# A change to a kernel

A Trainium2 kernel in raw Bass. Each change is traced through the code before it is run; then its result is given, and at the end why.

## The inputs

From the reference program:

~~~python
kernel_name = 'mk_rec_standalone_d1_rec_r8_2739f8'
_drawn_inputs = setup_inputs
def setup_inputs(seed: int=0):
    np.random.seed(seed)
    _w = jnp.asarray
    def _rec_inputs():
        import jax
        import jax.numpy as jnp
        _rk = jax.random.key(seed)
        r_diag_idx = jax.random.randint(jax.random.fold_in(_rk, 1), (2048, 32, 8), 0, 12500, jnp.int32)
        r_proc_idx = jax.random.randint(jax.random.fold_in(_rk, 2), (2048, 32, 8), 0, 12500, jnp.int32)
        return (r_diag_idx, r_proc_idx)
    r_diag_idx, r_proc_idx = _rec_inputs()
    def _L0_rec_setup():
        import jax, jax.numpy as jnp
        import numpy as np
        def _pool(embedding, idx):
            e = embedding[idx]
            return e.mean(axis=2).sum(axis=1)
        def _lstm(x, W_ih, W_hh, b_ih, b_hh):
            H = W_hh.shape[1]
            gx = x @ W_ih.T + (b_ih + b_hh)
            def step(carry, gx_t):
                h, c = carry
                gates = gx_t + h @ W_hh.T
                i, f, g, o = jnp.split(gates, 4)
                i, f, o = (jax.nn.sigmoid(i), jax.nn.sigmoid(f), jax.nn.sigmoid(o))
                g = jnp.tanh(g)
                c = f * c + i * g
                h = o * jnp.tanh(c)
                return ((h, c), h)
            h0 = jnp.zeros((H,), x.dtype)
            c0 = jnp.zeros((H,), x.dtype)
            _, hs = jax.lax.scan(step, (h0, c0), gx)
            return hs
        key = jax.random.key(seed)
        ks = jax.random.split(key, 12)
        T, A, B = (1024, 32, 8)
        V, D = (12500, 128)
        H1, H2, C = (512, 256, 100)
        s = 0.05
        return {'diag_idx': jax.random.randint(ks[0], (T, A, B), 0, V), 'proc_idx': jax.random.randint(ks[1], (T, A, B), 0, V), 'embedding': jax.random.normal(ks[2], (V, D), jnp.float32) * s, 'W_ih': jax.random.normal(ks[3], (4 * H1, 2 * D), jnp.float32) * s, 'W_hh': jax.random.normal(ks[4], (4 * H1, H1), jnp.float32) * s, 'b_ih': jax.random.normal(ks[5], (4 * H1,), jnp.float32) * s, 'b_hh': jax.random.normal(ks[6], (4 * H1,), jnp.float32) * s, 'W1': jax.random.normal(ks[7], (H2, H1), jnp.float32) * s, 'b1': jax.random.normal(ks[8], (H2,), jnp.float32) * s, 'W_out': jax.random.normal(ks[9], (C, H2), jnp.float32) * s, 'b_out': jax.random.normal(ks[10], (C,), jnp.float32) * s}
    _L0_rec_all = _L0_rec_setup()
    _L0_rec_in = {k: v for k, v in _L0_rec_all.items() if k in ('embedding', 'W_ih', 'W_hh', 'b_ih', 'b_hh', 'W1', 'b1', 'W_out', 'b_out')}
    del _L0_rec_all
    return {'r_diag_idx': r_diag_idx, 'r_proc_idx': r_proc_idx, 'L0_rec_embedding': _L0_rec_in['embedding'], 'L0_rec_W_ih': _L0_rec_in['W_ih'], 'L0_rec_W_hh': _L0_rec_in['W_hh'], 'L0_rec_b_ih': _L0_rec_in['b_ih'], 'L0_rec_b_hh': _L0_rec_in['b_hh'], 'L0_rec_W1': _L0_rec_in['W1'], 'L0_rec_b1': _L0_rec_in['b1'], 'L0_rec_W_out': _L0_rec_in['W_out'], 'L0_rec_b_out': _L0_rec_in['b_out']}
def setup_inputs(seed=0):
    import zlib
    import numpy as np
    out = dict(_drawn_inputs(seed))
    spreads = {}
    factors = {}
    for name, (base, spread) in spreads.items():
        noise = np.random.default_rng([zlib.crc32(name.encode()), seed]).standard_normal(out[name].shape)
        drawn = base * np.exp(spread * noise) if base else spread * noise
        out[name] = jnp.asarray(drawn.astype(out[name].dtype))
    for name, factor in factors.items():
        out[name] = (out[name] * factor).astype(out[name].dtype)
    return out
~~~

## The kernel

This version passes the check below. Lines that stand in the diff are not repeated here, as marked.

~~~python
from contextlib import ExitStack
import concourse.bass as bass
from concourse import mybir
ALU = mybir.AluOpType
ACT = mybir.ActivationFunctionType
AX = mybir.AxisListType
F32 = mybir.dt.float32
BF16 = mybir.dt.bfloat16
I32 = mybir.dt.int32
I16 = mybir.dt.int16
P = 128
T = 2048
V, D = 12500, 128
POOLED = 256
MEAN_OVER = 8
HALVES = POOLED // P
ROWS = 2 * T
LO = 128
HI = -(-V // LO)
BLOCK = 128
BLOCKS = ROWS // BLOCK
UNIT = 16
UNITS = BLOCK // UNIT
GROUP = 8
GROUPS = BLOCK // GROUP
CODE = LO + HI
TCHUNKS = 7
THI = HI // TCHUNKS
STAGED = 4
H = 512
G4 = 4 * H
KH = H // P
# ... lines 33 to 43 stand in the diff
        def sb(name, shape, dt):
            return ctx.enter_context(nc.sbuf_tensor(name, shape, dt))
        def sem(name):
            return ctx.enter_context(nc.semaphore(name))
        tparts = sb("tparts", [P, 3 * HI * D], BF16)
        counts = sb("counts", [P, 2 * HI * BLOCK], BF16)
        codes = sb("codes", [P, 2 * UNIT * HALVES * CODE], BF16)
        xT = sb("xT", [P, ROWS], F32)
        whh = sb("whh", [P, KH * G4], F32)
        raw = sb("raw", [P, 2, BLOCK * HALVES], I32)
# ... lines 54 to 67 stand in the diff
        def lo_codes(buf):
            at = buf * UC * CODE
            return codes[:, at:at + UC * LO].rearrange("p (c v) -> p c v", v=LO)
        def hi_codes(buf):
            at = buf * UC * CODE + UC * LO
            return codes[:, at:at + UC * HI].rearrange("p (c v) -> p c v", v=HI)
        SW = THI * D
        late_stage = counts[:, HI * BLOCK:HI * BLOCK + 2 * (TCHUNKS - STAGED) * SW].bitcast(F32)
        def stage(k):
# ... lines 77 to 82 stand in the diff
        bias3 = codes[:, 6 * G4:7 * G4]
        hs = counts[:, 0:2 * KH * T].bitcast(F32).rearrange("p (k c l) -> p k c l", k=KH, c=CH)
        hs_flat = counts[:, 0:2 * KH * T].bitcast(F32).rearrange("p (k t) -> p k t", k=KH)
        rest = tparts[:, :].bitcast(F32)
        taken = [0]
# ... lines 88 to 95 stand in the diff
        diff = carve(2 * P)
        sq = carve(2 * P)
        agree = carve(2 * P)
        agree_row = carve(1)
        redo = carve(1).bitcast(I32)
        w1_sb = carve(KH * H2).rearrange("p (k n) -> p k n", k=KH)
        wo_sb = carve(2 * C).rearrange("p (k n) -> p k n", k=2)
        b1_sb = carve(2)
        bo_sb = carve(C)
        h1 = [carve(2 * 512).rearrange("p (m n) -> p m n", m=2) for _ in range(2)]
        out_sb = carve(T // P * C).rearrange("p (n c) -> p n c", c=C)
# ... lines 107 to 112 stand in the diff
        codes_ready = sem("codes_ready")
        group_full = sem("group_full")
# ... lines 115 to 125 stand in the diff
        bias_zero = sem("bias_zero")
        biassel_zero = sem("biassel_zero")
        bias_split = sem("bias_split")
        zero_state = sem("zero_state")
        seam1 = sem("seam1")
        seam1_set = sem("seam1_set")
        seam2 = sem("seam2")
        compare = sem("compare")
# ... lines 134 to 142 stand in the diff
        y_out = sem("y_out")
        stored = sem("stored")
        class Run:
# ... lines 146 to 157 stand in the diff
                self.hT = sem(name + "_hT")
                self.kept = sem(name + "_kept")
# ... lines 160 to 165 stand in the diff
            def load_raw(b, buf):
                sp.dma_start(raw[:, buf, :], raw_idx[b]).then_inc(raw_in[buf], 16)
            load_raw(0, 0)
            load_raw(1, 1)
            full = table[0:(HI - 1) * LO, :].rearrange("(h l) d -> l h d", l=LO)
            for k in range(TCHUNKS):
                if k < TCHUNKS - 1:
                    sp.dma_start(stage(k).rearrange("p (h d) -> p h d", d=D),
                                 full[:, k * THI:(k + 1) * THI, :]).then_inc(table_in[k], 16)
                else:
                    sp.dma_start(stage(k)[:, 0:(THI - 1) * D].rearrange("p (h d) -> p h d", d=D),
                                 full[:, k * THI:HI - 1, :]).then_inc(table_in[k], 16)
                    sp.wait_ge(tail_zero, 1)
                    sp.dma_start(stage(k)[0:V - (HI - 1) * LO, (THI - 1) * D:THI * D],
                                 table[(HI - 1) * LO:V, :]).then_inc(table_in[k], 16)
            with sp.Fori(0, BLOCKS // 2 - 1) as i:
                for buf in range(2):
                    sp.wait_ge(decoded, i * 4 + 2 * buf + 2)
                    load_raw(2 * i + buf + 2, buf)
            sp.wait_ge(low_done, TCHUNKS)
            sp.dma_start(whh[:, :], w_hh).then_inc(whh_in, 16)
            sp.wait_ge(group_full, BLOCKS * GROUPS)
            sp.dma_start(late[:, 0:2 * G4], w_ih).then_inc(wih_in, 16)
            sp.wait_ge(bias_zero, 1)
            for q in range(3):
                sp.dma_start(bias[32 * q:32 * q + 1, :], b_ih).then_inc(bias_in, 16)
                sp.dma_start(bias[32 * q + 1:32 * q + 2, :], b_hh).then_inc(bias_in, 16)
            sp.wait_ge(x_full, BLOCKS)
            sp.dma_start(w1_sb, w1.rearrange("p (k n) -> p k n", k=KH)).then_inc(head_in, 16)
            sp.dma_start(wo_sb, w_out.rearrange("p (k n) -> p k n", k=2)).then_inc(head_in, 16)
            sp.dma_start(b1_sb, b1).then_inc(head_in, 16)
            sp.dma_start(bo_sb[0:1, :], b_out).then_inc(head_in, 16)
            out_v = out.rearrange("(n p) c -> p n c", p=P)
            for n in range(4):
                sp.wait_ge(y_out, 4 * n + 4)
                sp.dma_start(out_v[:, 4 * n:4 * n + 4, :], out_sb[:, 4 * n:4 * n + 4, :]).then_inc(stored, 16)
            sp.wait_ge(stored, 16 * 4)
        @block.tensor
        def _(pe):
            def histogram(b, u, first_block=False):
                buf = u % 2
                lo, hi = lo_codes(buf), hi_codes(buf)
                pe.wait_ge(codes_ready, b * UNITS + u + 1)
                for g in range(UNIT // GROUP):
                    if not (first_block and u == 0):
                        pe.wait_ge(group_out, b * GROUPS + 2 * u + g - 1)
                    for r in range(GROUP):
                        at = HI * (r % 4)
                        for half in range(HALVES):
                            col = (g * GROUP + r) * HALVES + half
# ... lines 216 to 281 stand in the diff
                        step(r, base + 2 * i + par, par, True)
                for par in range(2):
                    step(r, base + r.steps - 2 + par, par, par == 0)
            def seam(done):
                nc.tensor.matmul(ps[:, S_BANK, 0:P], shift[:, :], c_now, start=True, stop=True)
                nc.tensor.matmul(ps[:, S_BANK, P:2 * P], h_now, shift[:, :], start=True, stop=True).then_inc(done, 1)
            def begin_warm():
                pe.wait_ge(zero_state, 2)
# ... lines 290 to 314 stand in the diff
                        pe.wait_ge(h1_ready, q - 3)
                    for k in range(KH):
                        mm = nc.tensor.matmul(ps[:, q % 4, :], w1_sb[:, k, m * P:(m + 1) * P],
# ... lines 318 to 323 stand in the diff
                    if y >= 2:
                        pe.wait_ge(y_out, y - 1)
                    o = ps[:, 4 + y % 2, 0:C]
                    nc.tensor.matmul(o, ones[0:1, :], bo_sb[0:1, :], start=True, stop=False)
                    for m in range(2):
# ... lines 329 to 349 stand in the diff
                nc.scalar.activation(cnt(par)[:, :, g * GROUP:(g + 1) * GROUP].rearrange("p h (b r) -> p h b r", b=2),
# ... lines 351 to 363 stand in the diff
                for par in range(2):
# ... lines 365 to 381 stand in the diff
                with act.Fori(0, r.steps // 2) as i:
                    for par in range(2):
# ... lines 384 to 394 stand in the diff
                    act.wait_ge(y_full, 4 * (n - 1))
                for m in range(2):
                    q = 2 * n + m
                    act.wait_ge(h1_full, q + 1)
                    nc.scalar.activation(h1[n % 2][:, m, :], ps[:, q % 4, :], ACT.Relu,
                                         bias=b1_sb[:, m:m + 1]).then_inc(h1_ready, 1)
        @block.vector
        def _(dve):
            nc.vector.memset(biassel[:, :], 0.0).then_inc(biassel_zero, 1)
# ... lines 404 to 412 stand in the diff
                low16 = raw[:, buf, :].bitcast(I16).rearrange("p (c e) -> p c e", e=2)[:, :, 0:1]\
                    .to_broadcast([P, BLOCK * HALVES, 2])
                nc.vector.tensor_scalar(lo2[:, :, :], low16, LO - 1, None, ALU.bitwise_and).then_inc(decoded, 1)
                nc.vector.tensor_scalar(hi2[:, :, :], low16, 7, None, ALU.logical_shift_right).then_inc(decoded, 1)
            def one_hot(codes_v, n, pairs, u):
                c = pairs[:, UC * u:UC * u + UC, :].unsqueeze(2).to_broadcast([P, UC, n // 2, 2])
                r = ramp[:, 0:n].rearrange("p (v e) -> p v e", e=2).unsqueeze(1).to_broadcast([P, UC, n // 2, 2])
                return nc.vector.tensor_tensor(codes_v.rearrange("p c (v e) -> p c v e", e=2), c, r, ALU.is_equal)
            def code_block(pair, b, buf, first=False):
                if not first:
                    dve.wait_ge(codes_ready, b * UNITS)
                decode(pair, buf)
                dve.wait_ge(decoded, 2 * b + 2)
                for u in range(UNITS):
                    if not (first and u < 2):
                        dve.wait_ge(group_full, b * GROUPS + 2 * (u - 1))
                    one_hot(lo_codes(u % 2), LO, lo2, u)
                    one_hot(hi_codes(u % 2), HI, hi2, u).then_inc(codes_ready, 1)
            code_block(0, 0, 0, first=True)
            code_block(0, 1, 1)
            with dve.Fori(1, BLOCKS // 2) as i:
                for buf in range(2):
                    code_block(i, 2 * i + buf, buf)
            dve.wait_ge(group_full, BLOCKS * GROUPS)
            nc.vector.memset(bias3, 0.0)
            nc.vector.memset(bias, 0.0).then_inc(bias_zero, 1)
            dve.wait_ge(bias_in, 16 * 6)
            dve.wait_ge(bias_zero, 1)
            done = 0
            for part_n in range(3):
                for q in range(part_n, 3):
                    rows = slice(32 * q, 32 * q + 32)
                    last = nc.vector.tensor_copy(bias3[rows, :], bias[rows, :])
                last.then_inc(bias_split, 1)
                done += 1
                if part_n < 2:
                    dve.wait_ge(bias_split, done)
                    for q in range(part_n + 1, 3):
                        rows = slice(32 * q, 32 * q + 32)
                        last = nc.vector.tensor_tensor(bias[rows, :], bias[rows, :], bias3[rows, :], ALU.subtract)
                    last.then_inc(bias_split, 1)
                    done += 1
                    dve.wait_ge(bias_split, done)
            dve.wait_ge(x_full, BLOCKS)
            nc.vector.memset(hT[0], 0.0).then_inc(zero_state, 1)
# ... lines 458 to 469 stand in the diff
                if r.keep:
                    dve.wait_ge(r.kept, s + 1)
                dve.wait_ge(r.turned, s + 1)
                nc.vector.tensor_copy(hT[1 - par], ps[:, T_BANK, 0:P]).then_inc(r.hT, 1)
            def run(r, base):
# ... lines 475 to 537 stand in the diff
                    .then_inc(r.xs_ready, 1)
            def keep(r, l, par):
                if r.keep:
                    nc.gpsimd.tensor_copy(hs[:, :, :, bass.ds(l, 1)],
                                          hT[1 - par].rearrange("p (k c) -> p k c", k=KH).unsqueeze(3))\
                        .then_inc(r.kept, 1)
            def keep_last(r, l, par):
                if r.keep:
                    h = hT[1 - par].rearrange("p (k c) -> p k c", k=KH).unsqueeze(3)
                    one = ones[:, :].rearrange("p (k c) -> p k c", k=KH).unsqueeze(3)
                    nc.gpsimd.tensor_tensor(hs[:, :, :, l:l + 1], h, one, ALU.mult).then_inc(r.kept, 1)
            def run(r, base):
                for par in range(2):
                    fetch(r, par, par)
                with pool.Fori(0, r.steps // 2 - 1) as i:
                    for par in range(2):
                        pool.wait_ge(r.hT, base + 2 * i + par + 1)
                        fetch(r, 2 * i + par + 2, par)
                        keep(r, 2 * i + par, par)
# ... lines 557 to 572 stand in the diff
    import concourse.bacc as bacc
    from concourse.bass_utils import run_bass_kernel_spmd
    def a(x):
        return np.asarray(x)
    idx = np.stack([a(r_diag_idx), a(r_proc_idx)]).reshape(BLOCKS, BLOCK, HALVES, P).transpose(0, 3, 1, 2)
    order = [2, 0, 1, 3]
    def gates(w):
        return w.reshape(4, NJ, P, -1)[order].transpose(1, 0, 2, 3).reshape(G4, -1)
    def tall(w):
        n = w.shape[0]
        return w.reshape(n, -1, P).transpose(2, 1, 0).reshape(P, -1)
    arrays = {
        "raw_idx": idx.reshape(BLOCKS, P, BLOCK * HALVES),
        "table": a(L0_rec_embedding),
        "w_ih": tall(gates(a(L0_rec_W_ih))),
        "w_hh": tall(gates(a(L0_rec_W_hh))),
        "b_ih": gates(a(L0_rec_b_ih)).reshape(1, G4),
        "b_hh": gates(a(L0_rec_b_hh)).reshape(1, G4),
        "w1": tall(a(L0_rec_W1)),
        "b1": a(L0_rec_b1).reshape(2, P).T,
        "w_out": tall(a(L0_rec_W_out)),
        "b_out": a(L0_rec_b_out).reshape(1, C),
    }
    arrays = {name: np.ascontiguousarray(x) for name, x in arrays.items()}
    nc = bacc.Bacc("TRN2", target_bir_lowering=False, num_devices=1)
    args = [nc.dram_tensor(name, x.shape, mybir.dt.from_np(x.dtype), kind="ExternalInput").ap()
            for name, x in arrays.items()]
    out = nc.dram_tensor("out", (T, C), F32, kind="ExternalOutput").ap()
    lstm_kernel(nc, *args, out)
    got = run_bass_kernel_spmd(nc, [arrays], core_ids=[0])
    return got.results[0]["out"]
~~~

## The check

Each version is built for the chip and then run in the instruction-level simulator with its race detector on. The run must end, and the outputs must be finite and agree with the reference within bounds. A version can fail by a data race, a semaphore race, a deadlock, NaN or inf, wrong values, a read of memory that it has not written, or a refusal by the build. The simulator fills memory that was never written with NaN and refuses most reads of bytes that still belong to an earlier tile.

## Change 1, to the kernel above

~~~diff
--- before.py
+++ after.py
@@ -33,11 +33,11 @@
 NJ = H // P
 CH = 32
 L = T // CH
-WARM = 56
+WARM = 52
 TOL = 2.0 ** -19
 H2 = 256
 C = 100
-SEGMENTS = ((0, 0, 256), (1, 256, 128), (2, 384, 128))
+GIF, OUTG = (0, 0, 384), (1, 384, 128)
 def lstm_kernel(nc, raw_idx, table, w_ih, w_hh, b_ih, b_hh, w1, b1, w_out, b_out, out):
     ctx = ExitStack()
     with ctx:
@@ -54,14 +54,17 @@
         lo2 = sb("lo2", [P, BLOCK * HALVES, 2], I16)
         hi2 = sb("hi2", [P, BLOCK * HALVES, 2], I16)
         ramp = sb("ramp", [P, LO], I16)
-        ramp32 = sb("ramp32", [P, LO], I32)
+        ramp32 = counts[:, 0:2 * LO].bitcast(I32)
         ident = sb("ident", [P, P], F32)
         shift = sb("shift", [P, P], F32)
         biassel = sb("biassel", [P, CH], BF16)
         ones = sb("ones", [P, P], F32)
-        def part(n, hi):
-            at = (n * HI + hi) * D
-            return tparts[:, at:at + D]
+        xparts = sb("xparts", [P, 2, 3 * D], F32)
+        tparts_v = tparts[:, :].rearrange("p (h n d) -> p h n d", n=3, d=D)
+        def parts(hi):
+            return tparts[:, hi * 3 * D:(hi + 1) * 3 * D]
+        def tpart(n, k):
+            return tparts_v[:, k * THI:(k + 1) * THI, n, :]
         def cnt(buf):
             return counts[:, buf * HI * BLOCK:(buf + 1) * HI * BLOCK].rearrange("p (h r) -> p h r", r=BLOCK)
         UC = UNIT * HALVES
@@ -77,6 +80,8 @@
             if k < STAGED:
                 return whh[:, k * SW:(k + 1) * SW]
             return late_stage[:, (k - STAGED) * SW:(k - STAGED + 1) * SW]
+        def stage_v(k):
+            return stage(k).rearrange("p (h d) -> p h d", d=D)
         late = codes[:, :].bitcast(F32)
         wih = late[:, 0:2 * G4].rearrange("p (k n) -> p k n", k=2)
         bias = late[:, 2 * G4:3 * G4]
@@ -88,8 +93,11 @@
         def carve(n):
             taken[0] += n
             return rest[:, taken[0] - n:taken[0]]
-        tanh_g, sig_i, sig_f, sig_o, tanh_c = (carve(P) for _ in range(5))
-        ig, fc, c_now, h_now = (carve(P) for _ in range(4))
+        gc = carve(2 * P)
+        sig_if = carve(2 * P)
+        products = carve(2 * P)
+        tanh_g, c_now = gc[:, 0:P], gc[:, P:2 * P]
+        sig_o, tanh_c, h_now = (carve(P) for _ in range(3))
         hT = [carve(P) for _ in range(2)]
         xs = [carve(2 * CH).rearrange("p (s c) -> p s c", s=2) for _ in range(2)]
         start = carve(2 * P)
@@ -107,6 +115,7 @@
         whh_v = whh[:, :].rearrange("p (k n) -> p k n", k=KH)
         ps = ctx.enter_context(nc.psum_tensor("ps", [P, 8, 512], F32))
         X_BANK = 4
+        XT_BANK = 6
         T_BANK, S_BANK = 6, 7
         raw_in = [sem(f"raw_in{i}") for i in range(2)]
         decoded = sem("decoded")
@@ -115,11 +124,16 @@
         group_out = sem("group_out")
         x_full = sem("x_full")
         x_out = sem("x_out")
+        x_half = sem("x_half")
+        x_summed = sem("x_summed")
+        xT_full = sem("xT_full")
+        xT_out = sem("xT_out")
         table_in = [sem(f"table_in{k}") for k in range(TCHUNKS)]
         tail_zero = sem("tail_zero")
         top_done, mid_done, low_done = sem("top_done"), sem("mid_done"), sem("low_done")
         rest1_done, rest2_done = sem("rest1_done"), sem("rest2_done")
-        consts = sem("consts")
+        ones_set, ident_set, shift_set, biassel_set = (sem(x) for x in ("ones_set", "ident_set", "shift_set",
+                                                                         "biassel_set"))
         ramp_ready = sem("ramp_ready")
         blank = sem("blank")
         whh_in, wih_in, bias_in, head_in = sem("whh_in"), sem("wih_in"), sem("bias_in"), sem("head_in")
@@ -134,9 +148,7 @@
         compare_step = sem("compare_step")
         agree_sum = sem("agree_sum")
         redo_set = sem("redo_set")
-        seam3 = sem("seam3")
-        seam3_set = sem("seam3_set")
-        main_stored = sem("main_stored")
+        restarted = sem("restarted")
         h1_full = sem("h1_full")
         h1_ready = sem("h1_ready")
         y_full = sem("y_full")
@@ -146,12 +158,11 @@
             def __init__(self, name, first, steps, keep):
                 self.first, self.steps, self.keep = first, steps, keep
                 self.xs_ready = sem(name + "_xs_ready")
-                self.full = [sem(f"{name}_full{s}") for s in range(3)]
-                self.gi = sem(name + "_gi")
-                self.f = sem(name + "_f")
+                self.full = [sem(f"{name}_full{s}") for s in range(2)]
+                self.gif = sem(name + "_gif")
                 self.tc = sem(name + "_tc")
                 self.o = sem(name + "_o")
-                self.fc = sem(name + "_fc")
+                self.terms = sem(name + "_terms")
                 self.c = sem(name + "_c")
                 self.h = sem(name + "_h")
                 self.turned = sem(name + "_turned")
@@ -160,6 +171,9 @@
         warm = Run("warm", L - WARM, WARM, False)
         main = Run("main", 0, L, True)
         again = Run("again", 0, L, True)
+        def redo_needed(eng, n):
+            eng.wait_ge(redo_set, n + 1)
+            return eng.If(eng.value_load(redo[0:1, 0:1], min_val=0, max_val=1) > 0)
         block = ctx.enter_context(nc.Block())
         @block.sync
         def _(sp):
@@ -216,66 +230,78 @@
                             mm = nc.tensor.matmul(ps[:, 2 * g + r // 4, at:at + HI], lo[:, col, :], hi[:, col, :],
                                                   start=(half == 0), stop=(half == HALVES - 1))
                     mm.then_inc(group_full, 1)
-            def pool_slice(b, par, u, of):
+            def pool_slice(b, par, u, of, table_waits=False):
                 if u == 0:
                     pe.wait_ge(group_out, b * GROUPS + GROUPS)
                 c = cnt(par)
                 for hi in range(HI * u // of, HI * (u + 1) // of):
-                    for n in range(3):
-                        mm = nc.tensor.matmul(ps[:, X_BANK + par, 0:BLOCK], part(n, hi), c[:, hi, :],
-                                              start=(hi == 0 and n == 0), stop=(hi == HI - 1 and n == 2))
+                    if table_waits and (hi % THI == 0 or hi == HI * u // of):
+                        pe.wait_ge(low_done, hi // THI + 1)
+                    mm = nc.tensor.matmul(ps[:, X_BANK + par, 0:3 * D], c[:, hi, :], parts(hi),
+                                          start=(hi == 0), stop=(hi == HI - 1))
                 if u == of - 1:
                     mm.then_inc(x_full, 1)
+            def turn(b, par):
+                pe.wait_ge(x_summed, b + 1)
+                nc.tensor.transpose(ps[:, XT_BANK, par * BLOCK:(par + 1) * BLOCK], xparts[:, par, 0:D],
+                                    ident[:, :]).then_inc(xT_full, 1)
             for u in range(UNITS):
                 histogram(0, u, first_block=True)
-            pe.wait_ge(low_done, TCHUNKS)
+            pe.wait_ge(ident_set, 1)
+            for u in range(UNITS):
+                histogram(1, u)
+                pool_slice(0, 0, u, UNITS, table_waits=True)
             with pe.Fori(0, BLOCKS // 2 - 1) as i:
                 for par in range(2):
                     for u in range(UNITS):
-                        histogram(2 * i + par + 1, u)
-                        if u == 0 and par == 0:
-                            pe.wait_ge(x_out, 2 * i)
-                        pool_slice(2 * i + par, par, u, UNITS)
-            for u in range(UNITS):
-                histogram(BLOCKS - 1, u)
-                if u == 0:
-                    pe.wait_ge(x_out, BLOCKS - 2)
-                pool_slice(BLOCKS - 2, 0, u, UNITS)
-            pool_slice(BLOCKS - 1, 1, 0, 1)
+                        histogram(2 * i + par + 2, u)
+                        pool_slice(2 * i + par + 1, 1 - par, u, UNITS)
+                        if u == 2:
+                            turn(2 * i + par, par)
+            pool_slice(BLOCKS - 1, 1, 0, 2)
+            turn(BLOCKS - 2, 0)
+            pool_slice(BLOCKS - 1, 1, 1, 2)
+            turn(BLOCKS - 1, 1)
             def quad(j):
                 return slice(CH * j, CH * j + CH)
-            def x_part(r, par, segs):
-                for s, c0, n in segs:
-                    bank = 3 * par + s
+            def bias_part(par, seg):
+                s, c0, n = seg
+                for j in range(NJ):
+                    nc.tensor.matmul(ps[quad(j), 2 * par + s, 0:n], biassel[:, :],
+                                     bias3[:, j * 512 + c0:j * 512 + c0 + n], start=True, stop=False)
+            def x_part(par, seg):
+                s, c0, n = seg
+                for k in range(2):
                     for j in range(NJ):
-                        nc.tensor.matmul(ps[quad(j), bank, 0:n], biassel[:, :],
-                                         bias3[:, j * 512 + c0:j * 512 + c0 + n], start=True, stop=False)
-                    for k in range(2):
-                        for j in range(NJ):
-                            nc.tensor.matmul(ps[quad(j), bank, 0:n], xs[par][:, k, :],
-                                             wih[:, k, j * 512 + c0:j * 512 + c0 + n], start=False, stop=False)
-            def h_part(r, par):
-                for s, c0, n in SEGMENTS:
-                    bank = 3 * par + s
-                    for k in range(KH):
-                        for j in range(NJ):
-                            mm = nc.tensor.matmul(ps[quad(j), bank, 0:n], hT[par][:, CH * k:CH * k + CH],
-                                                  whh_v[:, k, j * 512 + c0:j * 512 + c0 + n],
-                                                  start=False, stop=(k == KH - 1))
-                    mm.then_inc(r.full[s], 1)
+                        nc.tensor.matmul(ps[quad(j), 2 * par + s, 0:n], xs[par][:, k, :],
+                                         wih[:, k, j * 512 + c0:j * 512 + c0 + n], start=False, stop=False)
+            def h_part(r, par, seg):
+                s, c0, n = seg
+                for k in range(KH):
+                    for j in range(NJ):
+                        mm = nc.tensor.matmul(ps[quad(j), 2 * par + s, 0:n], hT[par][:, CH * k:CH * k + CH],
+                                              whh_v[:, k, j * 512 + c0:j * 512 + c0 + n],
+                                              start=False, stop=(k == KH - 1))
+                mm.then_inc(r.full[s], 1)
             def step(r, s, par, more):
-                h_part(r, par)
+                h_part(r, par, GIF)
+                h_part(r, par, OUTG)
                 if more:
+                    bias_part(1 - par, OUTG)
+                    bias_part(1 - par, GIF)
                     pe.wait_ge(r.xs_ready, s + 2)
-                    x_part(r, 1 - par, SEGMENTS[0:1])
+                    x_part(1 - par, OUTG)
                 pe.wait_ge(r.h, s + 1)
                 nc.tensor.transpose(ps[:, T_BANK, 0:P], h_now, ident[:, :]).then_inc(r.turned, 1)
                 if more:
-                    x_part(r, 1 - par, SEGMENTS[1:])
+                    x_part(1 - par, GIF)
                     pe.wait_ge(r.hT, s + 1)
             def run(r, base, begin):
+                bias_part(0, OUTG)
+                bias_part(0, GIF)
                 pe.wait_ge(r.xs_ready, base + 1)
-                x_part(r, 0, SEGMENTS)
+                x_part(0, OUTG)
+                x_part(0, GIF)
                 begin()
                 with pe.Fori(0, r.steps // 2 - 1) as i:
                     for par in range(2):
@@ -290,25 +316,32 @@
                 pe.wait_ge(whh_in, 16)
             pe.wait_ge(wih_in, 16)
             pe.wait_ge(bias_split, 5)
-            pe.wait_ge(consts, 4)
+            pe.wait_ge(biassel_set, 1)
+            pe.wait_ge(shift_set, 1)
             run(warm, 0, begin_warm)
             seam(seam1)
             run(main, 0, lambda: pe.wait_ge(seam1_set, 1))
-            seam(seam2)
-            pe.wait_ge(compare, 1)
-            nc.tensor.matmul(ps[0:1, T_BANK, 0:1], agree_row, ones[:, 0:1], start=True, stop=True)\
-                .then_inc(agree_sum, 1)
-            pe.wait_ge(redo_set, 1)
-            flag = pe.value_load(redo[0:1, 0:1], min_val=0, max_val=1)
-            with pe.If(flag > 0):
-                with pe.Fori(0, CH - 1) as n:
-                    seam(seam3)
-                    pe.wait_ge(seam3_set, n + 1)
-                    run(again, n * L, lambda: None)
-                pe.wait_ge(again.kept, (CH - 1) * L + 2)
+            def vote(n):
+                seam(seam2)
+                pe.wait_ge(compare, n + 1)
+                nc.tensor.matmul(ps[0:1, T_BANK, 0:1], agree_row, ones[:, 0:1], start=True, stop=True)\
+                    .then_inc(agree_sum, 1)
+            vote(0)
             pe.wait_ge(main.kept, L + 2)
+            with redo_needed(pe, 0):
+                pe.wait_ge(restarted, 1)
+                run(again, 0, lambda: None)
+                vote(1)
+                pe.wait_ge(again.kept, L + 2)
+                with redo_needed(pe, 1):
+                    with pe.Fori(1, CH - 1) as n:
+                        seam(seam2)
+                        pe.wait_ge(restarted, n + 1)
+                        run(again, n * L, lambda: None)
+                    pe.wait_ge(again.kept, (CH - 1) * L + 2)
+                pe.nop()
             pe.wait_ge(head_in, 64)
-            for n in range(4):
+            def hidden(n):
                 for m in range(2):
                     q = 2 * n + m
                     if q >= 4:
@@ -318,6 +351,7 @@
                                               hs_flat[:, k, 512 * n:512 * n + 512],
                                               start=(k == 0), stop=(k == KH - 1))
                     mm.then_inc(h1_full, 1)
+            def head(n):
                 pe.wait_ge(h1_ready, 2 * n + 2)
                 for t in range(4):
                     y = 4 * n + t
@@ -329,21 +363,23 @@
                         mm = nc.tensor.matmul(o, h1[n % 2][:, m, P * t:P * t + P], wo_sb[:, m, :],
                                               start=False, stop=(m == 1))
                     mm.then_inc(y_full, 1)
+            hidden(0)
+            for n in range(4):
+                if n < 3:
+                    hidden(n + 1)
+                head(n)
         @block.scalar
         def _(act):
-            def tpart(n, k):
-                at = (n * HI + k * THI) * D
-                return tparts[:, at:at + THI * D]
             def split(step):
                 if step < TCHUNKS:
                     act.wait_ge(table_in[step], 32 if step == TCHUNKS - 1 else 16)
-                    nc.scalar.activation(tpart(0, step), stage(step), ACT.Copy).then_inc(top_done, 1)
+                    nc.scalar.activation(tpart(0, step), stage_v(step), ACT.Copy).then_inc(top_done, 1)
                 if 0 <= step - 1 < TCHUNKS:
                     act.wait_ge(rest1_done, step)
-                    nc.scalar.activation(tpart(1, step - 1), stage(step - 1), ACT.Copy).then_inc(mid_done, 1)
+                    nc.scalar.activation(tpart(1, step - 1), stage_v(step - 1), ACT.Copy).then_inc(mid_done, 1)
                 if 0 <= step - 2 < TCHUNKS:
                     act.wait_ge(rest2_done, step - 1)
-                    nc.scalar.activation(tpart(2, step - 2), stage(step - 2), ACT.Copy).then_inc(low_done, 1)
+                    nc.scalar.activation(tpart(2, step - 2), stage_v(step - 2), ACT.Copy).then_inc(low_done, 1)
             def counts_out(b, par, g):
                 act.wait_ge(group_full, b * GROUPS + g + 1)
                 at = ps[:, 2 * (g % 2):2 * (g % 2) + 2, 0:4 * HI].rearrange("p b (r h) -> p h b r", h=HI)
@@ -351,13 +387,20 @@
                                      at, ACT.Copy).then_inc(group_out, 1)
             def x_rows_out(b, par):
                 act.wait_ge(x_full, b + 1)
-                nc.scalar.activation(xT[:, bass.ds(b * BLOCK, BLOCK)], ps[:, X_BANK + par, 0:BLOCK], ACT.Copy,
+                nc.scalar.activation(xparts[:, par, :], ps[:, X_BANK + par, 0:3 * D], ACT.Copy,
                                      scale=1.0 / MEAN_OVER).then_inc(x_out, 1)
+            def x_turned_out(b, par):
+                act.wait_ge(xT_full, b + 1)
+                nc.scalar.activation(xT[:, bass.ds(b * BLOCK, BLOCK)], ps[:, XT_BANK, par * BLOCK:(par + 1) * BLOCK],
+                                     ACT.Copy).then_inc(xT_out, 1)
+            act.wait_ge(ones_set, 1)
+            nc.scalar.activation(xparts[:, 0, 0:1], ones[:, 0:1], ACT.Sigmoid)
             for g in range(GROUPS):
                 if g % 2 == 0:
                     split(g // 2)
                 counts_out(0, 0, g)
             split(UNITS)
+            act.wait_ge(low_done, TCHUNKS)
             for g in range(GROUPS):
                 counts_out(1, 1, g)
             with act.Fori(0, BLOCKS // 2 - 1) as i:
@@ -365,17 +408,17 @@
                     x_rows_out(2 * i + par, par)
                     for g in range(GROUPS):
                         counts_out(2 * i + par + 2, par, g)
+                        if g == 8:
+                            x_turned_out(2 * i + par, par)
             for par in range(2):
                 x_rows_out(BLOCKS - 2 + par, par)
+                x_turned_out(BLOCKS - 2 + par, par)
             def step(r, s, par):
-                b = 3 * par
                 act.wait_ge(r.full[0], s + 1)
-                nc.scalar.activation(tanh_g, ps[:, b, 0:P], ACT.Tanh)
-                nc.scalar.activation(sig_i, ps[:, b, P:2 * P], ACT.Sigmoid).then_inc(r.gi, 1)
+                nc.scalar.activation(sig_if, ps[:, 2 * par, P:3 * P], ACT.Sigmoid)
+                nc.scalar.activation(tanh_g, ps[:, 2 * par, 0:P], ACT.Tanh).then_inc(r.gif, 1)
                 act.wait_ge(r.full[1], s + 1)
-                nc.scalar.activation(sig_f, ps[:, b + 1, 0:P], ACT.Sigmoid).then_inc(r.f, 1)
-                act.wait_ge(r.full[2], s + 1)
-                nc.scalar.activation(sig_o, ps[:, b + 2, 0:P], ACT.Sigmoid).then_inc(r.o, 1)
+                nc.scalar.activation(sig_o, ps[:, 2 * par + 1, 0:P], ACT.Sigmoid).then_inc(r.o, 1)
                 act.wait_ge(r.c, s + 1)
                 nc.scalar.activation(tanh_c, c_now, ACT.Tanh).then_inc(r.tc, 1)
             def run(r, base):
@@ -384,11 +427,12 @@
                         step(r, base + 2 * i + par, par)
             run(warm, 0)
             run(main, 0)
-            act.wait_ge(redo_set, 1)
-            flag = act.value_load(redo[0:1, 0:1], min_val=0, max_val=1)
-            with act.If(flag > 0):
-                with act.Fori(0, CH - 1) as n:
-                    run(again, n * L)
+            with redo_needed(act, 0):
+                run(again, 0)
+                with redo_needed(act, 1):
+                    with act.Fori(1, CH - 1) as n:
+                        run(again, n * L)
+                act.nop()
             act.wait_ge(head_in, 64)
             for n in range(4):
                 if n >= 2:
@@ -404,9 +448,9 @@
             dve.wait_ge(biassel_zero, 1)
             for q in range(3):
                 last = nc.vector.memset(biassel[32 * q:32 * q + 2, :], 1.0)
-            last.then_inc(consts, 1)
+            last.then_inc(biassel_set, 1)
             dve.wait_ge(ramp_ready, 1)
-            nc.vector.tensor_copy(ramp[:, :], ramp32[:, :]).then_inc(ramp_ready, 1)
+            nc.vector.tensor_copy(ramp[:, :], ramp32).then_inc(ramp_ready, 1)
             dve.wait_ge(ramp_ready, 2)
             def decode(b, buf):
                 dve.wait_ge(raw_in[buf], 16 * b + 16)
@@ -458,12 +502,10 @@
             nc.vector.memset(c_now, 0.0).then_inc(zero_state, 1)
             dve.wait_ge(zero_state, 2)
             def step(r, s, par):
-                dve.wait_ge(r.gi, s + 1)
-                nc.vector.tensor_tensor(ig, sig_i, tanh_g, ALU.mult)
-                dve.wait_ge(r.f, s + 1)
-                nc.vector.tensor_tensor(fc, sig_f, c_now, ALU.mult).then_inc(r.fc, 1)
-                dve.wait_ge(r.fc, s + 1)
-                nc.vector.tensor_tensor(c_now, fc, ig, ALU.add).then_inc(r.c, 1)
+                dve.wait_ge(r.gif, s + 1)
+                nc.vector.tensor_tensor(products, sig_if, gc, ALU.mult).then_inc(r.terms, 1)
+                dve.wait_ge(r.terms, s + 1)
+                nc.vector.tensor_tensor(c_now, products[:, 0:P], products[:, P:2 * P], ALU.add).then_inc(r.c, 1)
                 dve.wait_ge(r.o, s + 1)
                 dve.wait_ge(r.tc, s + 1)
                 nc.vector.tensor_tensor(h_now, sig_o, tanh_c, ALU.mult).then_inc(r.h, 1)
@@ -475,63 +517,74 @@
                 with dve.Fori(0, r.steps // 2) as i:
                     for par in range(2):
                         step(r, base + 2 * i + par, par)
+            def from_seam(done):
+                nc.vector.tensor_copy(c_now, ps[:, S_BANK, 0:P])
+                nc.vector.tensor_copy(hT[0], ps[:, S_BANK, P:2 * P])
+                nc.vector.tensor_copy(start, ps[:, S_BANK, 0:2 * P]).then_inc(done, 1)
+            def vote(n):
+                dve.wait_ge(seam2, n + 1)
+                nc.vector.tensor_tensor(diff, ps[:, S_BANK, 0:2 * P], start, ALU.subtract).then_inc(compare_step, 1)
+                dve.wait_ge(compare_step, 3 * n + 1)
+                nc.vector.tensor_tensor(sq, diff, diff, ALU.mult).then_inc(compare_step, 1)
+                dve.wait_ge(compare_step, 3 * n + 2)
+                nc.vector.tensor_scalar(agree, sq, TOL * TOL, None, ALU.is_le).then_inc(compare_step, 1)
+                dve.wait_ge(compare_step, 3 * n + 3)
+                nc.vector.tensor_reduce(agree_row, agree, AX.X, ALU.add).then_inc(compare, 1)
+                dve.wait_ge(agree_sum, n + 1)
+                nc.vector.tensor_scalar(redo[0:1, :], ps[0:1, T_BANK, 0:1], float(2 * P * P), None, ALU.is_lt)\
+                    .then_inc(redo_set, 1)
             run(warm, 0)
             dve.wait_ge(seam1, 1)
             dve.wait_ge(warm.hT, WARM)
-            nc.vector.tensor_copy(c_now, ps[:, S_BANK, 0:P])
-            nc.vector.tensor_copy(hT[0], ps[:, S_BANK, P:2 * P])
-            nc.vector.tensor_copy(start, ps[:, S_BANK, 0:2 * P]).then_inc(seam1_set, 1)
-            dve.wait_ge(seam1_set, 1)
+            from_seam(seam1_set)
             run(main, 0)
-            dve.wait_ge(seam2, 1)
-            nc.vector.tensor_tensor(diff, ps[:, S_BANK, 0:2 * P], start, ALU.subtract).then_inc(compare_step, 1)
-            dve.wait_ge(compare_step, 1)
-            nc.vector.tensor_tensor(sq, diff, diff, ALU.mult).then_inc(compare_step, 1)
-            dve.wait_ge(compare_step, 2)
-            nc.vector.tensor_scalar(agree, sq, TOL * TOL, None, ALU.is_le).then_inc(compare_step, 1)
-            dve.wait_ge(compare_step, 3)
-            nc.vector.tensor_reduce(agree_row, agree, AX.X, ALU.add).then_inc(compare, 1)
-            dve.wait_ge(agree_sum, 1)
-            nc.vector.tensor_scalar(redo[0:1, :], ps[0:1, T_BANK, 0:1], float(2 * P * P), None, ALU.is_lt)\
-                .then_inc(redo_set, 1)
-            dve.wait_ge(redo_set, 1)
-            flag = dve.value_load(redo[0:1, 0:1], min_val=0, max_val=1)
-            with dve.If(flag > 0):
-                with dve.Fori(0, CH - 1) as n:
-                    dve.wait_ge(seam3, n + 1)
-                    nc.vector.tensor_copy(c_now, ps[:, S_BANK, 0:P])
-                    dve.wait_ge(main.hT, L)
-                    dve.wait_ge(again.hT, n * L)
-                    dve.wait_ge(main.kept, L + 2)
-                    dve.wait_ge(again.kept, n * L + 2)
-                    nc.vector.tensor_copy(hT[0], ps[:, S_BANK, P:2 * P]).then_inc(seam3_set, 1)
-                    run(again, n * L)
+            vote(0)
+            with redo_needed(dve, 0):
+                dve.wait_ge(main.kept, L + 2)
+                from_seam(restarted)
+                run(again, 0)
+                vote(1)
+                with redo_needed(dve, 1):
+                    with dve.Fori(1, CH - 1) as n:
+                        dve.wait_ge(again.kept, n * L + 2)
+                        dve.wait_ge(seam2, n + 2)
+                        from_seam(restarted)
+                        run(again, n * L)
+                dve.nop()
             for y in range(T // P):
                 dve.wait_ge(y_full, y + 1)
                 nc.vector.tensor_copy(out_sb[:, y, :], ps[:, 4 + y % 2, 0:C]).then_inc(y_out, 1)
         @block.gpsimd
         def _(pool):
-            nc.gpsimd.iota(ramp32[:, :], pattern=[[1, LO]], base=0, channel_multiplier=0).then_inc(ramp_ready, 1)
+            nc.gpsimd.iota(ramp32, pattern=[[1, LO]], base=0, channel_multiplier=0).then_inc(ramp_ready, 1)
             nc.gpsimd.memset(stage(TCHUNKS - 1)[:, (THI - 1) * D:THI * D], 0.0).then_inc(tail_zero, 1)
             nc.gpsimd.memset(ident[:, :], 0.0).then_inc(blank, 1)
             nc.gpsimd.memset(shift[:, :], 0.0).then_inc(blank, 1)
-            nc.gpsimd.memset(ones[:, :], 1.0).then_inc(consts, 1)
+            nc.gpsimd.memset(ones[:, :], 1.0).then_inc(ones_set, 1)
             pool.wait_ge(blank, 2)
             nc.gpsimd.affine_select(out=ident[:, :], in_=ident[:, :], compare_op=ALU.not_equal, fill=1.0,
-                                    base=0, pattern=[[-1, P]], channel_multiplier=1).then_inc(consts, 1)
+                                    base=0, pattern=[[-1, P]], channel_multiplier=1).then_inc(ident_set, 1)
             nc.gpsimd.affine_select(out=shift[:, :], in_=shift[:, :], compare_op=ALU.not_equal, fill=1.0,
                                     base=1, pattern=[[-1, P]], channel_multiplier=1).then_inc(blank, 1)
             pool.wait_ge(blank, 3)
-            nc.gpsimd.memset(shift[:, :].rearrange("p (j c) -> p j c", c=CH)[:, :, 0:1], 0.0).then_inc(consts, 1)
+            nc.gpsimd.memset(shift[:, :].rearrange("p (j c) -> p j c", c=CH)[:, :, 0:1], 0.0).then_inc(shift_set, 1)
             def rest(n, k, wait, done):
                 pool.wait_ge(wait, k + 1)
-                at = (n * HI + k * THI) * D
-                nc.gpsimd.tensor_tensor(stage(k), stage(k), tparts[:, at:at + THI * D], ALU.subtract).then_inc(done, 1)
+                nc.gpsimd.tensor_tensor(stage_v(k), stage_v(k), tpart(n, k), ALU.subtract).then_inc(done, 1)
             for step in range(TCHUNKS + 1):
                 if step < TCHUNKS:
                     rest(0, step, top_done, rest1_done)
                 if step >= 1:
                     rest(1, step - 1, mid_done, rest2_done)
+            def sum_parts(b, par):
+                pool.wait_ge(x_out, b + 1)
+                top, mid, low = (xparts[:, par, n * D:(n + 1) * D] for n in range(3))
+                nc.gpsimd.tensor_tensor(mid, mid, low, ALU.add).then_inc(x_half, 1)
+                pool.wait_ge(x_half, b + 1)
+                nc.gpsimd.tensor_tensor(top, top, mid, ALU.add).then_inc(x_summed, 1)
+            with pool.Fori(0, BLOCKS // 2) as i:
+                for par in range(2):
+                    sum_parts(2 * i + par, par)
             x_v = xT[:, :].rearrange("p (s c l) -> p s c l", s=2, c=CH)
             def fetch(r, l, par):
                 nc.gpsimd.tensor_copy(xs[par].unsqueeze(3), x_v[:, :, :, bass.ds(l + r.first, 1)])\
@@ -557,16 +610,17 @@
                 for par in range(2):
                     pool.wait_ge(r.hT, base + r.steps - 1 + par)
                     keep_last(r, r.steps - 2 + par, par)
-            pool.wait_ge(x_out, BLOCKS)
+            pool.wait_ge(xT_out, BLOCKS)
             pool.sem_inc(main.kept, 2)
             run(warm, 0)
             run(main, 0)
-            pool.wait_ge(redo_set, 1)
-            flag = pool.value_load(redo[0:1, 0:1], min_val=0, max_val=1)
-            with pool.If(flag > 0):
+            with redo_needed(pool, 0):
                 pool.sem_inc(again.kept, 2)
-                with pool.Fori(0, CH - 1) as n:
-                    run(again, n * L)
+                run(again, 0)
+                with redo_needed(pool, 1):
+                    with pool.Fori(1, CH - 1) as n:
+                        run(again, n * L)
+                pool.nop()
 def kernel(r_diag_idx, r_proc_idx, L0_rec_embedding, L0_rec_W_ih, L0_rec_W_hh, L0_rec_b_ih, L0_rec_b_hh,
            L0_rec_W1, L0_rec_b1, L0_rec_W_out, L0_rec_b_out):
     import numpy as np
~~~

### Trace

1. Diff in order.
   - WARM 56→52. SEGMENTS becomes GIF (384 columns) and OUTG (128).
   - `ramp32` aliases `counts[:, 0:2*LO]`. New `xparts`. `tparts` is laid out (h n d).
   - `gc`, `sig_if`, `products` are carved. XT_BANK=6. New semaphores; `consts` is split in four.
   - PE: `pool_slice` swaps operands, `turn` is added, the `x_out` waits are removed, and gate banks become 2*par+s.
   - The redo is split into `vote(0)`, one pass, `vote(1)` and a loop. The head is pipelined.
   - ACT: `x_turned_out`, a dummy Sigmoid, and a `low_done` wait. DVE: fused products and `from_seam`. Pool: `sum_parts`.

2. Space in bytes per partition: tparts 75264, counts 50176, codes 28928, xT 16384, whh 32768, raw 2048, lo2 and hi2 2048, ramp 256, ident, shift and ones 1536, biassel 64, xparts 3072. The sum is 212544. The Trainium skill (SBUF page) gives 224−16 KiB, about 208 KiB, so under 448 bytes remain. A separate `ramp32` (512) would overflow; aliased, it fits. Small builder constants are not printed and could only matter above that margin.

3. Is `ramp32` overwritten too early? It holds bytes 0..511 of counts. The first overwrite is `counts_out(0,0,0)`, after group_full 1, after codes_ready, after DVE's `wait_ge(ramp_ready, 2)`. The late stage starts at column 12544. No overlap in time.

4. Table layout: `tpart(n,k)` is [P,14,128] with row step 384, and `stage_v(k)` is [P,14,128]. `parts(hi)` takes 384 contiguous columns, top, mid, low. The product has lhsT counts [128 lo, 128 rows] and rhs [128, 384], giving [rows, 384], 1536 bytes in one bank. With `table_waits`, slice u=0 covers hi 0..11 and waits low_done 1; u=1 covers 12..23, waiting 1 at 12 and 2 at 14. ACT issues low(k) after mid(k) and top(k), so low_done covers all three parts.

5. Now that histogram(1) no longer waits for low_done, can `counts_out(1,...)` overwrite the late stages? ACT has `act.wait_ge(low_done, TCHUNKS)` first; each low copy follows rest2_done, the last Pool access to its stage. Do ACT and PE block each other? The splits need only DMA, Pool and ACT; PE's pool_slice(0) needs group_out 16, then low_done 7, both reached by ACT before counts_out(1). It proceeds.

6. Removed `x_out` waits: may pool_slice(b) overwrite bank 4+b%2 before x_rows_out(b−2) reads it? At u=0 it waits group_out ≥ 16b+16, and ACT issues x_rows_out(b−2) before counts_out(b). For b=2: x_rows_out(0), counts_out(2), then group_out 48. For b=31, pool_slice waits 512, after x_rows_out(29). ACT's strict FIFO carries this. `cnt(par)` is reused by counts_out(b) after x_rows_out(b−2) saw x_full b−1. Ordered.

7. Bank 6 halves: turn(b+1) writes the same bank that x_turned_out(b) reads, which the PSUM page calls a collision if simultaneous. turn(b+1) waits x_summed b+2, hence x_out b+2, hence x_rows_out(b+1), which ACT issues after x_turned_out(b). This holds in the loop (g==8) and the tail (30, then 31). `xparts[par]` is rewritten by x_rows_out(b+2), after x_turned_out(b) saw xT_full b+1, so Pool and PE have finished with it.

8. Loop trips: the PE loop runs i=0..14. The first does histogram 2, pool_slice(1,1), turn(0,0). The last par=1 does histogram 31, pool_slice(30,0), turn(29,1). The tail does slice 31 in halves 0..48 and 49..97, with turns 30 and 31. The ACT loop does rows 0..29 and counts 2..31. Could turn(b) at u=2 stall? It needs x_rows_out(b), which stands before counts_out(b+2). ACT's x_turned_out at g=8 needs turn(b), issued before histogram u=3, and counts g=8 comes from u=4. No cycle. `sum_parts` waits x_half between its dependent adds; both operands are in SBUF, legal for Pool. The transpose restores [d, row], the former xT layout.

9. `consts` split: PE reads `ones` in vote and head but never waits ones_set itself. ACT does, at its start, and every later group_out that PE waits on follows. ident_set, shift_set and biassel_set are waited for directly. ACT's dummy write to `xparts[:,0,0:1]` precedes its own x_rows_out(0), and reads a filled `ones`.

10. Recurrence: the first bias_part writes banks 1 and 0; pool_slice(31) already waited for all group_out. Within step s, bias_part(1−par) overwrites banks read by ACT at s−1: hT ≥ s follows h, which waited r.o and r.tc. The last step uses par=1, so a new run's banks 0 and 1 are free. T_BANK's first transpose follows xs_ready, which follows xT_out 32. Bits: GIF and OUTG lie in separate banks, one start=True per quadrant.

11. Gates: the order is g,i,f,o, so columns 0:P hold g and P:3P hold i,f. `sig_if * gc` gives i·g and f·c. The gif increment is on the later ACT instruction. c_now is written by DVE: was the removed `wait_ge(seam1_set,1)` needed? DVE's next read waits gif 1, which passes through PE's `seam1_set` wait; PE also waits `restarted` in redo passes.

12. WARM=52 gives first=12 and 26 even pairs. Poor convergence only triggers redo. Redo: again 0 starts from the seam2 state and waits main.kept 66. vote(1) makes seam2=2, compare=2, compare_step 6. At n=1, PE's seam makes 3 and DVE waits n+2=3; restarted reaches 2, PE waits 2. The last n is 30, and kept totals 31·64+2, matching `(CH - 1) * L + 2`. The 31 repeat passes suffice for 32 chunks.

13. Is `redo` rewritten by vote(1) while another engine still loads it? PE, ACT and Pool each loaded it before taking part in the pass that vote(1) depends on. Ordered. S_BANK is rewritten only after `seam1_set`, `restarted` or `compare`.

14. xs reuse: fetch(s+2,par) waits hT s+1, after x_part for step s was issued before h_part(s) and completed in PE order. The next run's fetches follow the final hT waits.

15. Head: PE order is hidden 0, 1, head 0, hidden 2, head 1, hidden 3, head 2, head 3. hidden(2) waits h1_ready 1 and 2; hidden(3) waits 3 and 4, from ACT n=1, which has no y_full wait. ACT n=2 needs y_full 4 (head 0), and n=3 needs 8 (head 1). Banks 0–3 and 4–5 stay apart. No cycle.

16. Weighing: no fault was met. The riskiest new access is the transpose into bank 6 beside ACT's read of its other half, closed by `pe.wait_ge(x_summed, b + 1)` through ACT's order. The remaining doubt is the margin of under 448 bytes and the builder's handling of nested If. The forecast is a pass.

Verdict before the run: it passes the check (chance of passing: 86 in 100).

### Result

The version passed the check.

## Why change 1 passed

A near version failed with a semaphore race:

~~~text
SemaphoreRace: Pool (I-3577) increments semaphore 125:consts from 3 to 4 and is not ordered after Activation (I-2719)'s wait for it >= 3, which can be met by DVE (I-3150) (incremented it to 1) and also by this update: on hardware the wait may pass after either.
~~~

From that version to this one (the hunks that bear on the fault; 6 others are left out):

~~~diff
--- before.py
+++ after.py
@@ -133,5 +133,6 @@
         top_done, mid_done, low_done = sem("top_done"), sem("mid_done"), sem("low_done")
         rest1_done, rest2_done = sem("rest1_done"), sem("rest2_done")
-        consts = sem("consts")
+        ones_set, ident_set, shift_set, biassel_set = (sem(x) for x in ("ones_set", "ident_set", "shift_set",
+                                                                         "biassel_set"))
         ramp_ready = sem("ramp_ready")
         blank = sem("blank")
@@ -247,5 +248,5 @@
             for u in range(UNITS):
                 histogram(0, u, first_block=True)
-            pe.wait_ge(consts, 3)
+            pe.wait_ge(ident_set, 1)
             for u in range(UNITS):
                 histogram(1, u)
@@ -316,5 +317,6 @@
             pe.wait_ge(wih_in, 16)
             pe.wait_ge(bias_split, 5)
-            pe.wait_ge(consts, 4)
+            pe.wait_ge(biassel_set, 1)
+            pe.wait_ge(shift_set, 1)
             run(warm, 0, begin_warm)
             seam(seam1)
@@ -388,5 +394,5 @@
                 nc.scalar.activation(xT[:, bass.ds(b * BLOCK, BLOCK)], ps[:, XT_BANK, par * BLOCK:(par + 1) * BLOCK],
                                      ACT.Copy).then_inc(xT_out, 1)
-            act.wait_ge(consts, 3)
+            act.wait_ge(ones_set, 1)
             nc.scalar.activation(xparts[:, 0, 0:1], ones[:, 0:1], ACT.Sigmoid)
             for g in range(GROUPS):
@@ -442,5 +449,5 @@
             for q in range(3):
                 last = nc.vector.memset(biassel[32 * q:32 * q + 2, :], 1.0)
-            last.then_inc(consts, 1)
+            last.then_inc(biassel_set, 1)
             dve.wait_ge(ramp_ready, 1)
             nc.vector.tensor_copy(ramp[:, :], ramp32).then_inc(ramp_ready, 1)
@@ -552,12 +561,12 @@
             nc.gpsimd.memset(ident[:, :], 0.0).then_inc(blank, 1)
             nc.gpsimd.memset(shift[:, :], 0.0).then_inc(blank, 1)
-            nc.gpsimd.memset(ones[:, :], 1.0).then_inc(consts, 1)
+            nc.gpsimd.memset(ones[:, :], 1.0).then_inc(ones_set, 1)
             pool.wait_ge(blank, 2)
             nc.gpsimd.affine_select(out=ident[:, :], in_=ident[:, :], compare_op=ALU.not_equal, fill=1.0,
-                                    base=0, pattern=[[-1, P]], channel_multiplier=1).then_inc(consts, 1)
+                                    base=0, pattern=[[-1, P]], channel_multiplier=1).then_inc(ident_set, 1)
             nc.gpsimd.affine_select(out=shift[:, :], in_=shift[:, :], compare_op=ALU.not_equal, fill=1.0,
                                     base=1, pattern=[[-1, P]], channel_multiplier=1).then_inc(blank, 1)
             pool.wait_ge(blank, 3)
-            nc.gpsimd.memset(shift[:, :].rearrange("p (j c) -> p j c", c=CH)[:, :, 0:1], 0.0).then_inc(consts, 1)
+            nc.gpsimd.memset(shift[:, :].rearrange("p (j c) -> p j c", c=CH)[:, :, 0:1], 0.0).then_inc(shift_set, 1)
             def rest(n, k, wait, done):
                 pool.wait_ge(wait, k + 1)
~~~

The set-up flags could most easily have broken. Change 1 makes PE need `ident` early and ACT need `ones` at its start, long before all four constants are wanted. In the near version both asked with a wait for 3 on `consts`, which had four increments: three from Pool (`ones`, `ident`, `shift`) and one from DVE (`biassel`).

The message shows ACT's `act.wait_ge(consts, 3)`. DVE's increment (I-3150) can be among the three that meet it, and so can Pool's I-3577, which nothing orders after the wait or after DVE's increment. I-3577 is likely the `shift` memset, Pool's last increment. The rule behind the message: an increment that a wait did not count, but that can stand in for one it counted so that the wait is met by it too, must be ordered after the wait or after the increments that the wait counted.

Here each flag has one increment and its own wait: `act.wait_ge(ones_set, 1)`, `pe.wait_ge(ident_set, 1)`, then `biassel_set` and `shift_set` before the warm run. The kernel before change 1 also used `consts`, but its printed wait was `pe.wait_ge(consts, 4)`, the full total, which only all four increments can meet.

By the code, any three of the four include at least two of Pool's, so `ones` and `ident` would likely have been written even in the near version; not run on a chip.

The other risk, bank 6 halves, is closed by `pe.wait_ge(x_summed, b + 1)` through ACT's order.

The trace in hindsight. Step 9 closes the risk that the near version shows: it finds ACT's wait on `ones_set` and the direct waits on `ident_set`, `shift_set` and `biassel_set`. It checks that the data are ready, without asking whether a shared count would be a semaphore race. Steps 5 to 8 close the early block 1 work, the removed `x_out` waits and bank 6. The byte sum recounts to 212544, leaving under 448. The pass settles both doubts of step 16: the build accepts the space and the nested If. Whether the simulated run entered the redo branches is not printed, so steps 12 and 13 rest on the code alone.

To carry over. When a change adds an early wait on a semaphore that several engines increment, check whether its value is the full total; if it is lower, an increment that can stand in for one the wait counted, and that is ordered neither after the wait nor after the increments that the wait counted, races with it, and one semaphore per event avoids that.
